# A change to a kernel

A Trainium2 kernel in raw Bass. Each change is traced through the code before it is run; then its result is given, and at the end why.

## The inputs

From the reference program:

~~~python
kernel_name = 'mk_gnn_preln_d2_gnn_r32_b66fb5'
~~~

The reference program's inputs, by name, type and shape:

~~~text
x: float32 [625, 256]
src: int32 [10625]
dst: int32 [10625]
edge_weight: float32 [10625]
L0_gnn_W0: float32 [512, 256]
L0_gnn_b0: float32 [256]
L0_gnn_W1: float32 [512, 256]
L0_gnn_b1: float32 [256]
L0_gnn_W2: float32 [512, 256]
L0_gnn_b2: float32 [256]
L0_gnn_Wf: float32 [1024, 256]
L0_gnn_bf: float32 [256]
L1_gnn_W: float32 [256, 256]
L1_gnn_bias: float32 [256]
L1_gnn_gamma: float32 [256]
L1_gnn_beta: float32 [256]
~~~

## The kernel

This version passes the check below. Parts that the changes do not touch are left out, as marked.

~~~python
from contextlib import ExitStack
import concourse.bass as bass
from concourse import mybir
F32 = mybir.dt.float32
F32R = mybir.dt.float32r
BF16 = mybir.dt.bfloat16
F16 = mybir.dt.float16
I32 = mybir.dt.int32
U8 = mybir.dt.uint8
ALU = mybir.AluOpType
ACT = mybir.ActivationFunctionType
AX = mybir.AxisListType
P = 128
NODES = 625
EDGES = 10625
D = 256
KF = D // P
LAYERS = 3
NB = 5
BLK = NODES // NB
EP = 125
TILES = EDGES // EP
PER = TILES // NB
NODES_E = NODES + 1
HALVES = ((0, 312), (312, NODES_E))
KINDS = 4
WINDOW = 28
MARGIN = 10
PRE = PER + 2
RING = 46
OH = (NB - 1) * BLK + P
SLOW = 5
STAGES = 5
LOW_AFTER = 33
HEAD_AFTER = 46
EPS = 1e-5
SCALAR_EARLY, SCALAR_LATER = (0, 6, 10), {0: (40, 43), 1: (58, 62, 66)}
SCALAR_TILES = SCALAR_EARLY + SCALAR_LATER[0] + SCALAR_LATER[1]
assert EP * TILES == EDGES and PER * NB == TILES and BLK * NB == NODES
def window_base(t):
    c, j = divmod(t, PER)
    return BLK * c + 22 * (j // 3) + 7 * (j % 3) - MARGIN
def window_pieces(r):
    out = []
    for t in range(TILES):
        base = window_base(t)
        lo, hi = max(base, BLK * r), min(base + WINDOW, BLK * (r + 1))
        if lo < hi:
            out.append((t, lo - base, lo - BLK * r, hi - lo))
    return out
def last_block(t):
    return min((window_base(t) + WINDOW - 1) // BLK, NB - 1)
class Steps:
    def __init__(self, eng, sem):
        self.eng, self.sem, self.n = eng, sem, 0
    def add(self, ins):
        self.n += 1
        ins.then_inc(self.sem, 1)
        return self.n
    def wait(self, n=None):
        self.eng.wait_ge(self.sem, self.n if n is None else n)
class Groups:
    def __init__(self, filled, banks):
        self.filled, self.banks = filled, banks
        self.index, self.bank, self.read, self.earlier = {}, {}, {}, {}
        self.last = {b: None for b in range(len(banks))}
        self.turn = 0
    def plan(self, names, read, first, banks=None):
        for i, name in enumerate(names):
            b = banks[i] if banks and banks[i] is not None else self.spare[self.turn % len(self.spare)]
            self.turn += not banks or banks[i] is None
            self.index[name] = len(self.index)
            self.bank[name], self.read[name] = self.banks[b], (read, first + i)
            self.earlier[name], self.last[b] = self.last[b], name
    def wait_free(self, eng, name):
        if self.earlier[name] is not None:
            eng.wait_ge(*self.read[self.earlier[name]])
    def wait_filled(self, eng, name):
        eng.wait_ge(self.filled, self.index[name] + 1)
def gnn_kernel(nc, x, src, dst, edge_weight, W0, b0, W1, b1, W2, b2, Wf, bf, W4, b4, gamma, beta, out):
    with ExitStack() as ctx:
        def psum(name, shape, dt):
            return ctx.enter_context(nc.psum_tensor(name, shape, dt))
        def sem(name):
            return ctx.enter_context(nc.semaphore(name))
        arena_base = (nc.sbuf_base + 31) // 32 * 32
        arena_top = [0]
        def size(shape, dt):
            n = 1
            for s in shape[1:]:
                n *= s
            return (n * {F32: 4, F32R: 4, I32: 4, BF16: 2, F16: 2}[dt] + 31) // 32 * 32
        def sb(name, shape, dt):
            t = nc.alloc_sbuf_tensor_at(name, shape, dt, offset=arena_base + arena_top[0])
            arena_top[0] += size(shape, dt)
            return t
        def overlay(start, end, specs):
            made = []
            for name, shape, dt in specs:
                made.append(nc.alloc_sbuf_tensor_at(name, shape, dt, offset=arena_base + start))
                start += size(shape, dt)
            assert start <= end, (start, end)
            return made
        ident = sb("ident", [P, P], F32)
# ... lines 105 to 121 left out
        worst = sb("worst", [1, 1], F32)
        distance = sb("distance", [EP, OH], F16)
        counts = sb("counts", [BLK, NB, NODES_E], F32R)
        weights = sb("weights", [BLK, NB, NODES], F32)
        stage = sb("stage", [BLK, STAGES, KINDS - 1, BLK], F32)
        x_in = sb("x_in", [BLK, NB, D], F32)
        bf_all = sb("bf_all", [BLK, D], F32)
        vec_rows = sb("vec_rows", [6 * KF, P], F32)
        vecs = sb("vecs", [P, 6 * KF], F32)
        stats = sb("stats", [P, NB, 6], F32)
        moments = sb("moments", [P, NB, 2], F32)
        rstd = sb("rstd", [P, NB], F32)
        scale = sb("scale", [P, KF], F32)
# ... lines 135 to 140 left out
        RAW = 3
        raw = [sb(f"raw{i}", [P, 2 * KF, D], F32) for i in range(RAW)]
        wd = [[sb(f"wd{l}_{s}", [P, KF, D], F32R) for s in ("hi", "lo")] for l in range(LAYERS)]
        wb = [[sb(f"wb{l}_{s}", [P, KF, D], F32R) for s in ("hi", "lo")] for l in range(LAYERS)]
# ... lines 145 to 170 left out
        fence = ctx.enter_context(nc.sbuf_tensor("arena", [P, arena_top[0] + 32], U8))
        bank = [psum(f"bank{i}", [P, 512], F32) for i in range(8)]
        built = [bank[i][:, :].rearrange("p (k n) -> p k n", k=KINDS) for i in range(NB)]
        edges_loaded = sem("edges_loaded")
        edge_weights_loaded = sem("edge_weights_loaded")
        vecs_loaded = sem("vecs_loaded")
        x_loaded = sem("x_loaded")
        bias_loaded = sem("bias_loaded")
        raw_loaded = [sem(f"raw_loaded{i}") for i in range(RAW)]
# ... lines 180 to 203 left out
        norm_ready = sem("norm_ready")
# ... lines 205 to 210 left out
        filled = sem("filled")
# ... lines 212 to 224 left out
        vecs_ready = sem("vecs_ready")
        xb_ready = sem("xb_ready")
# ... lines 227 to 233 left out
        out_ready = sem("out_ready")
        out_stored = sem("out_stored")
        QUADS = [(f, h) for h in range(2) for f in range(KF)]
        AGG = [(f, h) for f in range(KF) for h in range(2)]
        COUNT_COLS = ((0, BLK * (NB - 1)), (BLK * (NB - 1), NODES_E))
        TURNS = [[(r, s) for s in range(4)] for r in range(NB)] + [[(r, 4) for r in range(4)], [(4, 4)]]
        WT_TURNS = (range(0, 1), range(1, 4), range(4, len(TURNS)))
        LN_PARTS = ((0, 1), (2, 3), (4,))
        Y_GROUPS = [[(0, b) for b in range(4)], [(0, 4)], [(1, 0), (1, 1)], [(1, 2), (1, 3), (1, 4)]]
        groups = Groups(filled, bank)
        groups.spare = (5, 6, 7)
        groups.plan(["edges"], edge_cols_ready, 1)
        groups.plan(["vecs"], vecs_ready, 1)
        groups.plan(["dev"], flag_ready, 1)
        groups.plan([("h0", b) for b in range(NB)], h0_lo_ready, 1)
        groups.plan([("u", 0, b) for b in range(NB)], u_lo_ready, 1)
        groups.plan([("own", 0, q) for q in range(4)], own_ready, 1)
        groups.plan([("head", 0, b) for b in range(NB)], x1_added, 1)
        groups.plan([("cnt", 0)], count_rows_ready, 1)
        groups.spare, groups.turn = (4, 5, 6, 7), 0
        groups.plan([("z", 0, 0), ("z", 0, 1)], z_read, 1, banks=(0, 1))
        groups.plan([("cnt", 1)], count_rows_ready, 2)
# ... lines 256 to 276 left out
        LO_WF0, LO_W1, LO_W2, LO_WF1 = [(w_lo_vector, n) for n in (1, 3, 5, 6)]
        block = ctx.enter_context(nc.Block())
        @block.sync
        def _(sp):
            sp.dma_start(edge_rows_i[:, 0, :], src.rearrange("(t p) -> t p", p=EP)).then_inc(edges_loaded, 16)
            sp.dma_start(edge_rows_i[:, 1, :], dst.rearrange("(t p) -> t p", p=EP)).then_inc(edges_loaded, 16)
            for i, (slot, source, freed) in enumerate(raw_plan):
                if freed:
                    sp.wait_ge(*freed)
                sp.dma_start(raw[slot][:, 0:source.shape[1], :], source).then_inc(raw_loaded[slot], 16)
                if i == 0:
                    for k, v in enumerate((b0, b1, b2, b4, gamma, beta)):
                        sp.dma_start(vec_rows[KF * k:KF * k + KF, :],
                                     v.rearrange("(f p) -> f p", p=P)).then_inc(vecs_loaded, 16)
                    sp.dma_start(bf_all[:, :], bf.rearrange("(a d) -> a d", a=1).broadcast_to([BLK, D])).then_inc(bias_loaded, 16)
            for i, pairs in enumerate(Y_GROUPS):
                f, b = pairs[0]
                n = len(pairs)
                sp.wait_ge(out_ready, i + 1)
                sp.dma_start(out[BLK * b:BLK * (b + n), P * f:P * (f + 1)].rearrange("(b p) d -> p b d", p=BLK),
                             x_in[:, b:b + n, P * f:P * (f + 1)]).then_inc(out_stored, 16)
            sp.wait_ge(out_stored, 16 * len(Y_GROUPS))
        @block.gpsimd
        def _(pool):
            step = Steps(pool, pool_steps)
            step.add(pool.memset(ident[:, :], 0.0))
            step.wait()
            pool.affine_select(out=ident[:, :], in_=ident[:, :], compare_op=ALU.not_equal, fill=1.0,
# ... lines 305 to 318 left out
            for k in range(3):
                step.add(pool.tensor_copy(weight_parts[:, k, :], w))
                step.wait()
                if k < 2:
                    step.add(pool.tensor_tensor(weight_rest[:, k, :], w, weight_parts[:, k, :], ALU.subtract))
                    step.wait()
                    w = weight_rest[:, k, :]
            def weighted_windows(c, first=1):
                pool.wait_ge(window_ready, c + 1)
                hot = dst_hot[:, PER * c:PER * (c + 1), :, :]
                for k in range(first, KINDS):
                    part = weight_parts[:, k - 1, PER * c:PER * (c + 1)].unsqueeze(2).to_broadcast([EP, PER, WINDOW])
                    ins = pool.tensor_tensor(hot[:, :, k, :], hot[:, :, 0, :], part, ALU.mult)
                ins.then_inc(weighted_windows_ready, 1)
            def difference(l):
                r = raw[l]
                pool.wait_ge(raw_loaded[l], 16)
                pool.tensor_tensor(r[:, 0:KF, :], r[:, 0:KF, :], r[:, KF:2 * KF, :], ALU.subtract).then_inc(w_diff, 1)
            def low_part(n_hi, lo, source, hi):
                pool.wait_ge(w_hi, n_hi)
                pool.tensor_tensor(lo, source, hi.bitcast(F32), ALU.subtract).then_inc(w_lo_pool, 1)
            def sum_weights(g):
                r, s = divmod(g, NB)
                pool.wait_ge(block_copied, g + 1)
                part = stage[:, g % STAGES, :, :]
                step.add(pool.tensor_tensor(part[:, 1, :], part[:, 1, :], part[:, 2, :], ALU.add))
                step.wait()
                pool.tensor_tensor(weights[:, s, BLK * r:BLK * (r + 1)], part[:, 0, :], part[:, 1, :],
                                   ALU.add).then_inc(weights_summed, 1)
            def mask_own(l, h):
                a, e = HALVES[h]
                if l == 0:
                    pool.wait_ge(has_edge_ready, h + 1)
                for f in range(KF):
                    pool.wait_ge(own_ready, 4 * l + KF * h + f + 1)
                    pool.tensor_tensor(own[:, f, a:e], own[:, f, a:e], has_edge[:, a:e],
                                       ALU.mult).then_inc(own_masked, 1)
            difference(0)
            weighted_windows(0, first=2)
            low_part(1, wb[0][1][:, :, :], raw[0][:, KF:2 * KF, :], wb[0][0][:, :, :])
            weighted_windows(1)
            pool.wait_ge(bias_loaded, 16)
            pool.wait_ge(h0_ready, NB)
            pool.wait_ge(norm_ready, 1)
            pool.tensor_tensor(x_in[:, :, :], x_in[:, :, :],
                               bf_all[:, :].unsqueeze(1).to_broadcast([BLK, NB, D]), ALU.add).then_inc(xb_ready, 1)
            low_part(2, wd[0][1][:, :, :], raw[0][:, 0:KF, :], wd[0][0][:, :, :])
            weighted_windows(2)
            difference(1)
            difference(2)
            for g in range(NB * NB):
                sum_weights(g)
# ... lines 371 to 386 left out
        def _(dve):
            step = Steps(dve, vector_steps)
            dve.wait_ge(edges_loaded, 32)
            dve.tensor_copy(edge_rows[:, 0:2, :], edge_rows_i[:, :, :]).then_inc(edge_rows_ready, 1)
            stds = [0]
            def moments_of(b):
                step.add(dve.bn_stats(stats[0:BLK, b, :], x_in[:, b, :]))
            def variances(blocks):
                for b in blocks:
                    step.wait(step.n - len(blocks) + 1 if b == blocks[0] else None)
                    last = dve.bn_aggr(moments[0:BLK, b, :], stats[0:BLK, b, :])
                last.then_inc(variance_ready, 1)
            def scale_shift(blocks, ready):
                stds[0] += 1
                dve.wait_ge(std_ready, stds[0])
                lo, hi = blocks[0], blocks[-1] + 1
                step.add(dve.reciprocal(rstd[0:BLK, lo:hi], rstd[0:BLK, lo:hi]))
                step.wait()
                dve.scalar_tensor_tensor(out=shift[0:BLK, lo:hi], in0=moments[0:BLK, lo:hi, 0], scalar=-1.0,
                                         in1=rstd[0:BLK, lo:hi], op0=ALU.mult, op1=ALU.mult).then_inc(ready, 1)
# ... lines 407 to 414 left out
            dve.wait_ge(constants_ready, 3)
            def plain_window(c):
                hot = dst_hot[:, PER * c:PER * (c + 1), :, :]
                ids = node_id[:, 0:WINDOW].unsqueeze(1).to_broadcast([EP, PER, WINDOW])
                at = rel[:, c, :].unsqueeze(2).to_broadcast([EP, PER, WINDOW])
                dve.tensor_tensor(hot[:, :, 0, :], ids, at, ALU.is_equal).then_inc(window_ready, 1)
            def high_window(c):
                hot = dst_hot[:, PER * c:PER * (c + 1), :, :]
                dve.wait_ge(pool_steps, 2)
                dve.wait_ge(window_ready, c + 1)
                part = weight_parts[:, 0, PER * c:PER * (c + 1)].unsqueeze(2).to_broadcast([EP, PER, WINDOW])
                dve.tensor_tensor(hot[:, :, 1, :], hot[:, :, 0, :], part, ALU.mult).then_inc(high_window_ready, 1)
            def source_tile(t):
                if t not in SCALAR_TILES:
                    dve.tensor_scalar(src_hot[:, t % RING, :], node_id[:, :], edge_cols[:, 0, t:t + 1], None,
                                      ALU.is_equal).then_inc(src_hot_vector, 1)
            dve.wait_ge(x_loaded, 16)
            for b in range(NB):
                moments_of(b)
            variances(range(NB))
            plain_window(0)
            scale_shift(range(NB), norm_ready)
            groups.wait_filled(dve, "vecs")
            dve.tensor_copy(vecs[:, :], groups.bank["vecs"][:, 0:6 * KF]).then_inc(vecs_ready, 1)
            step.add(dve.tensor_scalar(dev[:, :], rel[:, :, :].rearrange("p c j -> p (c j)"),
                                       (WINDOW - 1) / 2, None, ALU.subtract))
            step.wait()
            dve.tensor_reduce(dev_max[:, :], dev[:, :], AX.X, ALU.max, apply_absolute_value=True).then_inc(dev_ready, 1)
            source_tile(1)
            groups.wait_filled(dve, "dev")
            step.add(dve.tensor_reduce(worst[:, :], groups.bank["dev"][0:1, 0:EP], AX.X, ALU.max))
            step.wait()
            dve.tensor_scalar(flag[:, :], worst[:, :], WINDOW / 2, None, ALU.is_gt).then_inc(flag_ready, 1)
            high_window(0)
            plain_window(1)
            def low_rows(name, b, n):
                dve.wait_ge(u_hi_ready, n)
                dve.tensor_tensor(u_lo[:, b, :], groups.bank[name][0:BLK, 0:D], u_hi[:, b, :].bitcast(F32),
                                  ALU.subtract).then_inc(u_lo_ready, 1)
            made = 2
            for b in range(NB):
                dve.wait_ge(h_hi_ready, b + 1)
                t2 = groups.bank[("h0", b)][:, 0:KF * BLK].rearrange("p (f n) -> p f n", f=KF)
                cols = slice(BLK * b, BLK * (b + 1))
                dve.tensor_tensor(h0_lo[:, :, cols], t2, h0_hi[:, :, cols].bitcast(F32),
                                  ALU.subtract).then_inc(h0_lo_ready, 1)
                for t in range(made, made + 1 + (b in (2, 3))):
                    source_tile(t)
                    made += 1
            plain_window(2)
            for b in range(NB):
                for t in range(made, made + 2):
                    source_tile(t)
                made += 2
                low_rows(("u", 0, b), b, b + 1)
            assert made == PRE
            plain_window(3)
            plain_window(4)
            dve.tensor_copy(ones_r[:, :], ones_f[:, :]).then_inc(ones_ready, 1)
            def low_part(n_hi, lo, source, hi):
                dve.wait_ge(w_hi, n_hi)
                dve.tensor_tensor(lo, source, hi.bitcast(F32), ALU.subtract).then_inc(w_lo_vector, 1)
            def low_parts(i):
                if i == 0:
                    low_part(3, wf01[1][:, 0:KF, :], raw[0][:, 0:KF, :], wf01[0][:, 0:KF, :])
                if i in (1, 2):
                    low_part(2 * i + 2, wb[i][1][:, :, :], raw[i][:, KF:2 * KF, :], wb[i][0][:, :, :])
                    low_part(2 * i + 3, wd[i][1][:, :, :], raw[i][:, 0:KF, :], wd[i][0][:, :, :])
                if i == 2:
                    low_part(8, wf01[1][:, KF:2 * KF, :], raw[0][:, KF:2 * KF, :], wf01[0][:, KF:2 * KF, :])
            def count_rows(i):
                a, e = COUNT_COLS[i]
                c = groups.bank[("cnt", i)][:, 0:e - a]
                if i == 0:
                    dve.wait_ge(block_built, NB * 3)
                    dve.wait_ge(weighted_windows_ready, 2)
                groups.wait_filled(dve, ("cnt", i))
                dve.tensor_scalar(has_edge[:, a:e], c, 1.0, None, ALU.min).then_inc(has_edge_ready, 1)
                dve.tensor_scalar(inv_count[:, a:e], c, 1.0, None, ALU.max).then_inc(counts_bounded, 1)
                dve.wait_ge(counts_bounded, i + 1)
                dve.reciprocal(inv_count[:, a:e], inv_count[:, a:e]).then_inc(count_rows_ready, 1)
            def add_head(l, b):
                if l == 0 and b == 0:
                    dve.wait_ge(xb_ready, 1)
                groups.wait_filled(dve, ("head", l, b))
                dve.wait_ge(x1_added, NB * (l - 1) + b + 1) if l else None
                dve.tensor_tensor(x_in[:, b, :], x_in[:, b, :], groups.bank[("head", l, b)][0:BLK, 0:D],
                                  ALU.add).then_inc(x1_added, 1)
            dve.wait_ge(flag_ready, 1)
            general = dve.value_load(flag[0:1, 0:1], min_val=0, max_val=1)
# ... lines 505 to 547 left out
            def turned(i, t):
                b, pairs = groups.bank[("wt", i)], TURNS[i]
                r, s = pairs[0]
                if len(pairs) == 1:
                    return b[0:BLK, 0:BLK], t[:, r, BLK * s:BLK * (s + 1)]
                if pairs[1][0] == r:
                    return b[0:BLK, 0:4 * BLK], t[:, r, BLK * s:BLK * (s + 4)]
                return b[0:BLK, 0:4 * BLK].rearrange("p (r n) -> p r n", r=4), t[:, r:r + 4, BLK * s:BLK * (s + 1)]
            def z_step(l, q):
                f, h = QUADS[q]
                a, e = HALVES[h]
                n = 4 * l + q + 1
                groups.wait_filled(dve, ("z", l, q))
                if l == 0 and f == 0:
                    dve.wait_ge(count_rows_ready, h + 1)
                dve.tensor_tensor(pre_t[:, f, a:e], groups.bank[("z", l, q)][:, 0:e - a], inv_count[:, a:e],
                                  ALU.mult).then_inc(z_read, 1)
                dve.wait_ge(z_read, n)
                dve.wait_ge(own_masked, n)
                dve.tensor_tensor(pre_t[:, f, a:e], pre_t[:, f, a:e], own[:, f, a:e], ALU.add).then_inc(z_ready, 1)
            def h_low(l, q):
                f, h = QUADS[q]
                a, e = HALVES[h]
                dve.wait_ge(h_hi_ready, NB + 4 * l + q + 1)
                dve.scalar_tensor_tensor(out=h_lo[l + 1][:, f, a:e], in0=pre_t[:, f, a:e], scalar=0.0,
                                         in1=h_hi[l + 1][:, f, a:e].bitcast(F32), op0=ALU.max,
                                         op1=ALU.subtract).then_inc(h_lo_ready, 1)
            def turned_low(i):
                dve.wait_ge(weights_t_hi, i + 1)
                p, lo = turned(i, weights_lo)
                dve.tensor_tensor(lo, p, turned(i, weights_hi)[1].bitcast(F32), ALU.subtract).then_inc(weights_t_lo, 1)
# ... lines 579 to 600 left out
            def h4_low(b):
                dve.wait_ge(h4_hi_ready, b + 1)
                t2 = groups.bank[("h4", b)][:, 0:KF * BLK].rearrange("p (f n) -> p f n", f=KF)
                cols = slice(BLK * b, BLK * (b + 1))
                dve.tensor_tensor(h4_lo[:, :, cols], t2, h4_hi[:, :, cols].bitcast(F32),
                                  ALU.subtract).then_inc(h4_lo_ready, 1)
            def moments_of_sum(b):
                dve.wait_ge(x1_added, NB * (LAYERS - 1) + b + 1)
                moments_of(b)
# ... lines 610 to 656 left out
            for i, pairs in enumerate(Y_GROUPS):
# ... lines 658 to 660 left out
                o = x_in[:, b:b + n, P * f:P * (f + 1)]
                dve.tensor_tensor(o, o, groups.bank[("y", i)][0:BLK, 0:P * n].rearrange("p (b d) -> p b d", b=n),
                                  ALU.add).then_inc(out_ready, 1)
        @block.scalar
        def _(act):
            act.dma_start(edge_rows[:, 2, :], edge_weight.rearrange("(t p) -> t p", p=EP)).then_inc(edge_weights_loaded, 16)
            act.dma_start(x_in[:, :, :], x.rearrange("(b p) d -> p b d", p=BLK)).then_inc(x_loaded, 16)
            copy = lambda o, i: nc.scalar.activation(o, i, ACT.Copy)
            stds = [0]
            act.wait_ge(ident_ready, 1)
            nc.scalar.activation(root_table[:, :], ident[0:1, 0:1], ACT.Sqrt)
            def root(o, variance):
                stds[0] += 1
                act.wait_ge(variance_ready, stds[0])
                nc.scalar.activation(o, variance, ACT.Sqrt, bias=eps[0:o.shape[0], :]).then_inc(std_ready, 1)
            def high_part(o, i):
                copy(o, i).then_inc(w_hi, 1)
            tiles_made = [0]
            def source_tile(t):
                if tiles_made[0]:
                    act.wait_ge(src_hot_scalar, tiles_made[0])
                tiles_made[0] += 1
                nc.scalar.activation(distance[:, :], node_id[:, :], ACT.Abs, bias=edge_cols[:, 0, t:t + 1],
                                     scale=-1.0).then_inc(distance_ready, 1)
                act.wait_ge(distance_ready, tiles_made[0])
                nc.scalar.activation(src_hot[:, t % RING, :], distance[:, :], ACT.Relu, bias=1.0,
                                     scale=-1.0).then_inc(src_hot_scalar, 1)
            def high_rows(name, b):
                groups.wait_filled(act, name)
                copy(u_hi[:, b, :], groups.bank[name][0:BLK, 0:D]).then_inc(u_hi_ready, 1)
            def own_terms(l, quads=range(4)):
                for q in quads:
                    f, h = QUADS[q]
                    a, e = HALVES[h]
                    groups.wait_filled(act, ("own", l, q))
                    if l >= 1:
                        act.wait_ge(z_ready, 4 * (l - 1) + q + 1)
                    nc.scalar.activation(own[:, f, a:e], groups.bank[("own", l, q)][:, 0:e - a], ACT.Identity,
                                         bias=vecs[:, KF * l + f:KF * l + f + 1]).then_inc(own_ready, 1)
            act.wait_ge(edge_cols_ready, 1)
            act.wait_ge(constants_ready, 3)
            source_tile(0)
            act.wait_ge(raw_loaded[0], 16)
            high_part(wb[0][0][:, :, :], raw[0][:, KF:2 * KF, :])
            def h0_high(b):
                groups.wait_filled(act, ("h0", b))
                t2 = groups.bank[("h0", b)][:, 0:KF * BLK].rearrange("p (f n) -> p f n", f=KF)
                copy(h0_hi[:, :, BLK * b:BLK * (b + 1)], t2).then_inc(h_hi_ready, 1)
            root(rstd[0:BLK, 0:NB], moments[0:BLK, 0:NB, 1])
            act.wait_ge(norm_ready, 1)
            for b in range(NB):
                nc.scalar.activation(h0[:, b, :], x_in[:, b, :], ACT.Relu, bias=shift[0:BLK, b:b + 1],
                                     scale=rstd[0:BLK, b:b + 1]).then_inc(h0_ready, 1)
                if b >= 2:
                    h0_high(b - 2)
            source_tile(6)
            h0_high(3)
            h0_high(4)
            source_tile(10)
            high_rows(("u", 0, 0), 0)
            act.wait_ge(w_diff, 1)
            high_part(wd[0][0][:, :, :], raw[0][:, 0:KF, :])
            for b in range(1, NB):
                high_rows(("u", 0, b), b)
            act.wait_ge(vecs_ready, 1)
            def copy_block(g):
                r, s = divmod(g, NB)
                act.wait_ge(block_built, g + 1)
                if g >= STAGES:
                    act.wait_ge(weights_summed, g - STAGES + 1)
                copy(counts[:, s, BLK * r:BLK * (r + 1)], built[g % NB][0:BLK, 0, 0:BLK])
                copy(stage[:, g % STAGES, :, :], built[g % NB][0:BLK, 1:KINDS, 0:BLK]).then_inc(block_copied, 1)
            for r in range(NB):
# ... lines 734 to 737 left out
                if r == 0:
                    act.wait_ge(raw_loaded[0], 32)
                    high_part(wf01[0][:, 0:KF, :], raw[0][:, 0:KF, :])
                    act.wait_ge(w_diff, 3)
# ... lines 742 to 748 left out
                if r == 2:
                    high_part(wf01[0][:, KF:2 * KF, :], raw[0][:, KF:2 * KF, :])
            act.wait_ge(raw_loaded[1], 32)
            high_part(wf23_hi[:, :, :], raw[1][:, :, :])
            def turned(i):
                b, pairs = groups.bank[("wt", i)], TURNS[i]
                r, s = pairs[0]
                if len(pairs) == 1:
                    return b[0:BLK, 0:BLK], weights_hi[:, r, BLK * s:BLK * (s + 1)]
                if pairs[1][0] == r:
                    return b[0:BLK, 0:4 * BLK], weights_hi[:, r, BLK * s:BLK * (s + 4)]
                return (b[0:BLK, 0:4 * BLK].rearrange("p (r n) -> p r n", r=4),
                        weights_hi[:, r:r + 4, BLK * s:BLK * (s + 1)])
            def turned_high(i):
                groups.wait_filled(act, ("wt", i))
                p, hi = turned(i)
                copy(hi, p).then_inc(weights_t_hi, 1)
            for l in range(LAYERS):
# ... lines 767 to 779 left out
                if l == 0:
                    act.wait_ge(raw_loaded[2], 32)
                    high_part(w4[0][:, :, :], raw[2][:, 0:KF, :])
            act.wait_ge(h_lo_ready, 4 * LAYERS)
            def h4_high(b):
                groups.wait_filled(act, ("h4", b))
                t2 = groups.bank[("h4", b)][:, 0:KF * BLK].rearrange("p (f n) -> p f n", f=KF)
                copy(h4_hi[:, :, BLK * b:BLK * (b + 1)], t2).then_inc(h4_hi_ready, 1)
            def h4_row(b):
                nc.scalar.activation(h4_rows[:, b, :], x_in[:, b, :], ACT.Relu, bias=shift[0:BLK, b:b + 1],
                                     scale=rstd[0:BLK, b:b + 1]).then_inc(h4_rows_ready, 1)
            def root4(n):
                part = LN_PARTS[n]
                root(rstd[0:BLK, part[0]:part[-1] + 1], moments[0:BLK, part[0]:part[-1] + 1, 1])
# ... lines 794 to 813 left out
                act.wait_ge(bn_ready, f + 1)
                for h, (a, e) in enumerate(HALVES):
                    e = min(e, NODES)
                    q = AGG.index((f, h))
                    nc.scalar.activation(pre_t[:, f, a:e], groups.bank[("agg", q)][:, 0:e - a], ACT.Relu,
                                         bias=shift[:, f:f + 1], scale=scale[:, f:f + 1]).then_inc(y_ready, 1)
        @block.tensor
        def _(pe):
            def three(o, lhs, rhs, start, stop):
                (lh, ll), (rh, rl) = lhs, rhs
                pe.matmul(o, lh, rh, start=start, stop=False)
                pe.matmul(o, ll, rh, start=False, stop=False)
                return pe.matmul(o, lh, rl, start=False, stop=stop)
            def fill(name):
                groups.wait_free(pe, name)
                return groups.bank[name]
            def keep_warm(n):
                for _ in range(n):
                    pe.matmul(bank[4][:, :], zeros_bf[:, :], node_id[:, 0:512], start=True, stop=True)
            pe.wait_ge(ident_ready, 1)
            pe.wait_ge(edge_rows_ready, 1)
            pe.wait_ge(edge_weights_loaded, 16)
            e3 = fill("edges")
            for v in range(3):
                ins = pe.transpose(e3[0:EP, TILES * v:TILES * (v + 1)], edge_rows[:, v, :], ident[0:TILES, 0:TILES])
            ins.then_inc(filled, 1)
            pe.wait_ge(constants_ready, 3)
            keep_warm(4)
            pe.wait_ge(vecs_loaded, 16 * 6)
            pe.transpose(fill("vecs")[:, 0:6 * KF], vec_rows[:, :], ident[0:6 * KF, 0:6 * KF]).then_inc(filled, 1)
            keep_warm(4)
            pe.wait_ge(dev_ready, 1)
            pe.transpose(fill("dev")[0:1, 0:EP], dev_max[:, :], ident[0:EP, 0:EP]).then_inc(filled, 1)
            def turn_h0(b):
                pe.wait_ge(h0_ready, b + 1)
                o = fill(("h0", b))
                for f in range(KF):
                    ins = pe.transpose(o[:, BLK * f:BLK * (f + 1)], h0[:, b, P * f:P * (f + 1)], ident[0:BLK, 0:BLK])
                ins.then_inc(filled, 1)
            def project(name, lhs, rhs, opens=True, closes=True):
                o = fill(name) if opens else groups.bank[name]
                for k in range(len(lhs)):
                    ins = three(o[0:BLK, 0:D], lhs[k], rhs[k], opens and k == 0, closes and k == len(lhs) - 1)
                if closes:
                    ins.then_inc(filled, 1)
            def feature_rows(hi, lo, b):
                return [(hi[:, k, BLK * b:BLK * (b + 1)], lo[:, k, BLK * b:BLK * (b + 1)]) for k in range(KF)]
            def neighbour_terms(l, blocks=range(NB)):
                for b in blocks:
                    if l == 0:
                        pe.wait_ge(h0_lo_ready, b + 1)
                        pe.wait_ge(*LO_WB0)
                    elif b in (0, 2):
                        pe.wait_ge(h_lo_ready, 4 * (l - 1) + (2 if b == 0 else 4))
                    project(("u", l, b), feature_rows(h_hi[l], h_lo[l], b),
                            [(wb[l][0][:, k, :], wb[l][1][:, k, :]) for k in range(KF)])
            def own_terms(l):
                for q, (f, h) in enumerate(QUADS):
                    a, e = HALVES[h]
                    o = fill(("own", l, q))
                    fc = slice(P * f, P * (f + 1))
                    for k in range(KF):
                        ins = three(o[:, 0:e - a], (wd[l][0][:, k, fc], wd[l][1][:, k, fc]),
                                    (h_hi[l][:, k, a:e], h_lo[l][:, k, a:e]), k == 0, k == KF - 1)
                    ins.then_inc(filled, 1)
            def head(l, blocks=range(NB)):
                (wh, c), (wl, _) = wf_of(l, 0), wf_of(l, 1)
                for b in blocks:
                    if l == LAYERS and b in (0, 2):
                        pe.wait_ge(h_lo_ready, 4 * (l - 1) + (2 if b == 0 else 4))
                    project(("head", min(l, LAYERS - 1), b), feature_rows(h_hi[l], h_lo[l], b),
                            [(wh[:, c + k, :], wl[:, c + k, :]) for k in range(KF)],
                            opens=(l < LAYERS), closes=(l != LAYERS - 1))
            def count_sums(i, a, e, low):
                pe.wait_ge(ones_ready, 1)
                o = groups.bank[("cnt", i)][:, a - COUNT_COLS[i][0]:e - COUNT_COLS[i][0]]
                parts = [counts, counts_lo] if low else [counts]
                pe.wait_ge(block_copied, NB * ((e - 1) // BLK + 1) if e < NODES else NB * NB)
                for part in parts:
                    for s in range(NB):
                        ins = pe.matmul(o, ones_r[:, :], part[:, s, a:e], start=(s == 0 and part is counts),
                                        stop=(s == NB - 1 and part is parts[-1]), skip_group_check=True)
                return ins
            turn_h0(0)
            turn_h0(1)
            turn_h0(2)
            keep_warm(2)
            jobs = {0: lambda: turn_h0(3), 1: lambda: turn_h0(4), 3: lambda: neighbour_terms(0, (0,)),
                    5: lambda: neighbour_terms(0, (1,)), 7: lambda: neighbour_terms(0, (2,)),
                    9: lambda: neighbour_terms(0, (3,)), 11: lambda: neighbour_terms(0, (4,))}
            def between(r):
                if r == 0:
                    pe.wait_ge(*LO_WD0)
                    own_terms(0)
                if r == 1:
                    pe.wait_ge(*LO_WF0)
                    head(0)
            pe.wait_ge(flag_ready, 1)
            general = pe.value_load(flag[0:1, 0:1], min_val=0, max_val=1)
            with pe.If(general > 0):
                for job in jobs.values():
                    job()
                pe.wait_ge(src_hot_vector, PRE - len(SCALAR_EARLY))
                pe.wait_ge(src_hot_scalar, len(SCALAR_EARLY))
                for i in range(SLOW):
                    pe.matmul(bank[0][:, 0:P], zeros_bf[:, :], zeros_bf[:, :], start=True, stop=True).then_inc(slow_slot_free, 1)
# ... lines 920 to 939 left out
                fill(("cnt", 0))
                count_sums(0, *COUNT_COLS[0], True).then_inc(filled, 1)
            with pe.Else():
                made = [0, 0]
                def wait_tile(t):
                    made[t in SCALAR_TILES] += 1
                    if t in SCALAR_TILES:
                        pe.wait_ge(src_hot_scalar, made[1])
                    else:
                        pe.wait_ge(src_hot_vector, made[0])
                    if t % PER == 0:
                        pe.wait_ge(high_window_ready, 1)
                        pe.wait_ge(weighted_windows_ready, t // PER + 1)
                seen = 0
                for r in range(NB):
                    pieces = window_pieces(r)
                    def place(s, i):
                        t, c0, n0, n = pieces[i]
                        return pe.matmul(built[s][:, :, n0:n0 + n], src_hot[:, t % RING, BLK * s:BLK * s + P],
                                         dst_hot[:, t, :, c0:c0 + n], start=(i == 0), stop=(i == len(pieces) - 1),
                                         skip_group_check=True)
# ... lines 961 to 973 left out
                    else:
                        for s in range(NB):
# ... lines 976 to 982 left out
                            if r == NB - 1 and s == 1:
                                count_sums(0, 2 * BLK, 4 * BLK, False).then_inc(filled, 1)
                    between(r)
                    if r == 2:
                        fill(("cnt", 0))
                        count_sums(0, 0, 2 * BLK, False)
            def sums(l, h):
# ... lines 990 to 1002 left out
                for k in range(NB):
                    if h == 0:
                        pe.wait_ge(u_lo_ready, NB * l + k + 1)
                    for f, q in quads:
# ... lines 1007 to 1009 left out
                        if k == NB - 1:
                            ins.then_inc(filled, 1)
            def turn_weights(indices):
                for i in indices:
                    pe.wait_ge(weights_summed, max(NB * r + s + 1 for r, s in TURNS[i]))
                    o = fill(("wt", i))
                    for n, (r, s) in enumerate(TURNS[i]):
                        ins = pe.transpose(o[0:BLK, BLK * n:BLK * (n + 1)], weights[:, s, BLK * r:BLK * (r + 1)],
                                           ident[0:BLK, 0:BLK])
                    ins.then_inc(filled, 1)
# ... lines 1020 to 1044 left out
            def turn_h4(b):
                pe.wait_ge(h4_rows_ready, b + 1)
                o = fill(("h4", b))
                for f in range(KF):
                    ins = pe.transpose(o[:, BLK * f:BLK * (f + 1)], h4_rows[:, b, P * f:P * (f + 1)], ident[0:BLK, 0:BLK])
                ins.then_inc(filled, 1)
            def product_g(b):
                pe.wait_ge(h4_lo_ready, b + 1)
                project(("g", b), feature_rows(h4_hi, h4_lo, b), [(w4[0][:, k, :], w4[1][:, k, :]) for k in range(KF)])
# ... lines 1054 to 1074 left out
_INS = ['x', 'src', 'dst', 'edge_weight', 'L0_gnn_W0', 'L0_gnn_b0', 'L0_gnn_W1', 'L0_gnn_b1', 'L0_gnn_W2', 'L0_gnn_b2',
        'L0_gnn_Wf', 'L0_gnn_bf', 'L1_gnn_W', 'L1_gnn_bias', 'L1_gnn_gamma', 'L1_gnn_beta']
def kernel(**inputs):
# ... lines 1078 to 1082 left out
    for name in _INS:
        a = _np.ascontiguousarray(inputs[name])
        arrays[f"in_{name}_dram"] = a
        args.append(nc.dram_tensor(f"in_{name}_dram", a.shape, mybir.dt.from_np(a.dtype), kind="ExternalInput").ap())
    args.append(nc.dram_tensor("out_dram", (NODES, D), F32, kind="ExternalOutput").ap())
# ... lines 1088 to 1090 left out
~~~

## The check

Each version is built for the chip and then run in the instruction-level simulator with its race detector on. The run must end, and the outputs must be finite and agree with the reference within bounds. A version can fail by a data race, a semaphore race, a deadlock, NaN or inf, wrong values, a read of memory that it has not written, or a refusal by the build. The simulator fills memory that was never written with NaN and refuses most reads of bytes that still belong to an earlier tile.

## Change 1, to the kernel above

~~~diff
--- before.py
+++ after.py
@@ -34,7 +34,8 @@
 LOW_AFTER = 33
 HEAD_AFTER = 46
 EPS = 1e-5
-SCALAR_EARLY, SCALAR_LATER = (0, 6, 10), {0: (40, 43), 1: (58, 62, 66)}
+FULL = 112
+SCALAR_EARLY, SCALAR_LATER = (0, 3, 14), {0: (40, 43), 1: (58, 62, 66)}
 SCALAR_TILES = SCALAR_EARLY + SCALAR_LATER[0] + SCALAR_LATER[1]
 assert EP * TILES == EDGES and PER * NB == TILES and BLK * NB == NODES
 def window_base(t):
@@ -125,7 +126,7 @@
         weights = sb("weights", [BLK, NB, NODES], F32)
         stage = sb("stage", [BLK, STAGES, KINDS - 1, BLK], F32)
         x_in = sb("x_in", [BLK, NB, D], F32)
-        bf_all = sb("bf_all", [BLK, D], F32)
+        bf_all = sb("bf_all", [P, D], F32)
         vec_rows = sb("vec_rows", [6 * KF, P], F32)
         vecs = sb("vecs", [P, 6 * KF], F32)
         stats = sb("stats", [P, NB, 6], F32)
@@ -243,9 +244,9 @@
         groups = Groups(filled, bank)
         groups.spare = (5, 6, 7)
         groups.plan(["edges"], edge_cols_ready, 1)
-        groups.plan(["vecs"], vecs_ready, 1)
         groups.plan(["dev"], flag_ready, 1)
         groups.plan([("h0", b) for b in range(NB)], h0_lo_ready, 1)
+        groups.plan(["vecs"], vecs_ready, 1)
         groups.plan([("u", 0, b) for b in range(NB)], u_lo_ready, 1)
         groups.plan([("own", 0, q) for q in range(4)], own_ready, 1)
         groups.plan([("head", 0, b) for b in range(NB)], x1_added, 1)
@@ -280,6 +281,7 @@
         def _(sp):
             sp.dma_start(edge_rows_i[:, 0, :], src.rearrange("(t p) -> t p", p=EP)).then_inc(edges_loaded, 16)
             sp.dma_start(edge_rows_i[:, 1, :], dst.rearrange("(t p) -> t p", p=EP)).then_inc(edges_loaded, 16)
+            sp.wait_ge(edges_loaded, 32)
             for i, (slot, source, freed) in enumerate(raw_plan):
                 if freed:
                     sp.wait_ge(*freed)
@@ -288,14 +290,14 @@
                     for k, v in enumerate((b0, b1, b2, b4, gamma, beta)):
                         sp.dma_start(vec_rows[KF * k:KF * k + KF, :],
                                      v.rearrange("(f p) -> f p", p=P)).then_inc(vecs_loaded, 16)
-                    sp.dma_start(bf_all[:, :], bf.rearrange("(a d) -> a d", a=1).broadcast_to([BLK, D])).then_inc(bias_loaded, 16)
+                    sp.dma_start(bf_all[:, :], bf.rearrange("(a d) -> a d", a=1).broadcast_to([P, D])).then_inc(bias_loaded, 16)
             for i, pairs in enumerate(Y_GROUPS):
                 f, b = pairs[0]
                 n = len(pairs)
+                to = out[BLK * b:BLK * (b + n), P * f:P * (f + 1)].rearrange("(b p) d -> p b d", p=BLK)
                 sp.wait_ge(out_ready, i + 1)
-                sp.dma_start(out[BLK * b:BLK * (b + n), P * f:P * (f + 1)].rearrange("(b p) d -> p b d", p=BLK),
-                             x_in[:, b:b + n, P * f:P * (f + 1)]).then_inc(out_stored, 16)
-            sp.wait_ge(out_stored, 16 * len(Y_GROUPS))
+                sp.dma_start(to[0:FULL], x_in[0:FULL, b:b + n, P * f:P * (f + 1)]).then_inc(out_stored, 16)
+            sp.wait_ge(out_stored, 16 * 2 * len(Y_GROUPS))
         @block.gpsimd
         def _(pool):
             step = Steps(pool, pool_steps)
@@ -353,15 +355,15 @@
                     pool.wait_ge(own_ready, 4 * l + KF * h + f + 1)
                     pool.tensor_tensor(own[:, f, a:e], own[:, f, a:e], has_edge[:, a:e],
                                        ALU.mult).then_inc(own_masked, 1)
+            weighted_windows(0, first=2)
             difference(0)
-            weighted_windows(0, first=2)
             low_part(1, wb[0][1][:, :, :], raw[0][:, KF:2 * KF, :], wb[0][0][:, :, :])
             weighted_windows(1)
             pool.wait_ge(bias_loaded, 16)
             pool.wait_ge(h0_ready, NB)
             pool.wait_ge(norm_ready, 1)
             pool.tensor_tensor(x_in[:, :, :], x_in[:, :, :],
-                               bf_all[:, :].unsqueeze(1).to_broadcast([BLK, NB, D]), ALU.add).then_inc(xb_ready, 1)
+                               bf_all[0:BLK, :].unsqueeze(1).to_broadcast([BLK, NB, D]), ALU.add).then_inc(xb_ready, 1)
             low_part(2, wd[0][1][:, :, :], raw[0][:, 0:KF, :], wd[0][0][:, :, :])
             weighted_windows(2)
             difference(1)
@@ -428,44 +430,48 @@
                 if t not in SCALAR_TILES:
                     dve.tensor_scalar(src_hot[:, t % RING, :], node_id[:, :], edge_cols[:, 0, t:t + 1], None,
                                       ALU.is_equal).then_inc(src_hot_vector, 1)
-            dve.wait_ge(x_loaded, 16)
-            for b in range(NB):
-                moments_of(b)
-            variances(range(NB))
-            plain_window(0)
-            scale_shift(range(NB), norm_ready)
-            groups.wait_filled(dve, "vecs")
-            dve.tensor_copy(vecs[:, :], groups.bank["vecs"][:, 0:6 * KF]).then_inc(vecs_ready, 1)
             step.add(dve.tensor_scalar(dev[:, :], rel[:, :, :].rearrange("p c j -> p (c j)"),
                                        (WINDOW - 1) / 2, None, ALU.subtract))
             step.wait()
             dve.tensor_reduce(dev_max[:, :], dev[:, :], AX.X, ALU.max, apply_absolute_value=True).then_inc(dev_ready, 1)
-            source_tile(1)
+            plain_window(0)
             groups.wait_filled(dve, "dev")
             step.add(dve.tensor_reduce(worst[:, :], groups.bank["dev"][0:1, 0:EP], AX.X, ALU.max))
             step.wait()
             dve.tensor_scalar(flag[:, :], worst[:, :], WINDOW / 2, None, ALU.is_gt).then_inc(flag_ready, 1)
+            source_tile(1)
             high_window(0)
+            source_tile(2)
+            dve.wait_ge(x_loaded, 32)
+            for b in range(NB):
+                moments_of(b)
+            variances(range(NB))
+            source_tile(4)
+            scale_shift(range(NB), norm_ready)
             plain_window(1)
             def low_rows(name, b, n):
                 dve.wait_ge(u_hi_ready, n)
                 dve.tensor_tensor(u_lo[:, b, :], groups.bank[name][0:BLK, 0:D], u_hi[:, b, :].bitcast(F32),
                                   ALU.subtract).then_inc(u_lo_ready, 1)
-            made = 2
+            for t in (5, 6):
+                source_tile(t)
+            made = 7
             for b in range(NB):
                 dve.wait_ge(h_hi_ready, b + 1)
                 t2 = groups.bank[("h0", b)][:, 0:KF * BLK].rearrange("p (f n) -> p f n", f=KF)
                 cols = slice(BLK * b, BLK * (b + 1))
                 dve.tensor_tensor(h0_lo[:, :, cols], t2, h0_hi[:, :, cols].bitcast(F32),
                                   ALU.subtract).then_inc(h0_lo_ready, 1)
-                for t in range(made, made + 1 + (b in (2, 3))):
+                for t in range(made, made + 1 + (b == 3)):
                     source_tile(t)
                     made += 1
+            groups.wait_filled(dve, "vecs")
+            dve.tensor_copy(vecs[:, :], groups.bank["vecs"][:, 0:6 * KF]).then_inc(vecs_ready, 1)
             plain_window(2)
             for b in range(NB):
-                for t in range(made, made + 2):
+                for t in range(made, made + 1 + (b == 0)):
                     source_tile(t)
-                made += 2
+                made += 1 + (b == 0)
                 low_rows(("u", 0, b), b, b + 1)
             assert made == PRE
             plain_window(3)
@@ -664,7 +670,9 @@
         @block.scalar
         def _(act):
             act.dma_start(edge_rows[:, 2, :], edge_weight.rearrange("(t p) -> t p", p=EP)).then_inc(edge_weights_loaded, 16)
-            act.dma_start(x_in[:, :, :], x.rearrange("(b p) d -> p b d", p=BLK)).then_inc(x_loaded, 16)
+            x_rows = x.rearrange("(b p) d -> p b d", p=BLK)
+            act.dma_start(x_in[0:FULL, :, :], x_rows[0:FULL]).then_inc(x_loaded, 16)
+            act.dma_start(x_in[FULL:BLK, :, :], x_rows[FULL:BLK]).then_inc(x_loaded, 16)
             copy = lambda o, i: nc.scalar.activation(o, i, ACT.Copy)
             stds = [0]
             act.wait_ge(ident_ready, 1)
@@ -700,23 +708,23 @@
             act.wait_ge(edge_cols_ready, 1)
             act.wait_ge(constants_ready, 3)
             source_tile(0)
-            act.wait_ge(raw_loaded[0], 16)
-            high_part(wb[0][0][:, :, :], raw[0][:, KF:2 * KF, :])
+            source_tile(3)
             def h0_high(b):
                 groups.wait_filled(act, ("h0", b))
                 t2 = groups.bank[("h0", b)][:, 0:KF * BLK].rearrange("p (f n) -> p f n", f=KF)
                 copy(h0_hi[:, :, BLK * b:BLK * (b + 1)], t2).then_inc(h_hi_ready, 1)
             root(rstd[0:BLK, 0:NB], moments[0:BLK, 0:NB, 1])
+            act.wait_ge(raw_loaded[0], 16)
+            high_part(wb[0][0][:, :, :], raw[0][:, KF:2 * KF, :])
             act.wait_ge(norm_ready, 1)
             for b in range(NB):
                 nc.scalar.activation(h0[:, b, :], x_in[:, b, :], ACT.Relu, bias=shift[0:BLK, b:b + 1],
                                      scale=rstd[0:BLK, b:b + 1]).then_inc(h0_ready, 1)
                 if b >= 2:
                     h0_high(b - 2)
-            source_tile(6)
             h0_high(3)
             h0_high(4)
-            source_tile(10)
+            source_tile(14)
             high_rows(("u", 0, 0), 0)
             act.wait_ge(w_diff, 1)
             high_part(wd[0][0][:, :, :], raw[0][:, 0:KF, :])
@@ -817,6 +825,12 @@
                     q = AGG.index((f, h))
                     nc.scalar.activation(pre_t[:, f, a:e], groups.bank[("agg", q)][:, 0:e - a], ACT.Relu,
                                          bias=shift[:, f:f + 1], scale=scale[:, f:f + 1]).then_inc(y_ready, 1)
+            for i, pairs in enumerate(Y_GROUPS):
+                f, b = pairs[0]
+                n = len(pairs)
+                to = out[BLK * b:BLK * (b + n), P * f:P * (f + 1)].rearrange("(b p) d -> p b d", p=BLK)
+                act.wait_ge(out_ready, i + 1)
+                act.dma_start(to[FULL:BLK], x_in[FULL:BLK, b:b + n, P * f:P * (f + 1)]).then_inc(out_stored, 16)
         @block.tensor
         def _(pe):
             def three(o, lhs, rhs, start, stop):
@@ -838,9 +852,6 @@
                 ins = pe.transpose(e3[0:EP, TILES * v:TILES * (v + 1)], edge_rows[:, v, :], ident[0:TILES, 0:TILES])
             ins.then_inc(filled, 1)
             pe.wait_ge(constants_ready, 3)
-            keep_warm(4)
-            pe.wait_ge(vecs_loaded, 16 * 6)
-            pe.transpose(fill("vecs")[:, 0:6 * KF], vec_rows[:, :], ident[0:6 * KF, 0:6 * KF]).then_inc(filled, 1)
             keep_warm(4)
             pe.wait_ge(dev_ready, 1)
             pe.transpose(fill("dev")[0:1, 0:EP], dev_max[:, :], ident[0:EP, 0:EP]).then_inc(filled, 1)
@@ -894,13 +905,14 @@
                         ins = pe.matmul(o, ones_r[:, :], part[:, s, a:e], start=(s == 0 and part is counts),
                                         stop=(s == NB - 1 and part is parts[-1]), skip_group_check=True)
                 return ins
-            turn_h0(0)
-            turn_h0(1)
-            turn_h0(2)
-            keep_warm(2)
-            jobs = {0: lambda: turn_h0(3), 1: lambda: turn_h0(4), 3: lambda: neighbour_terms(0, (0,)),
-                    5: lambda: neighbour_terms(0, (1,)), 7: lambda: neighbour_terms(0, (2,)),
-                    9: lambda: neighbour_terms(0, (3,)), 11: lambda: neighbour_terms(0, (4,))}
+            def turn_vecs():
+                pe.wait_ge(vecs_loaded, 16 * 6)
+                pe.transpose(fill("vecs")[:, 0:6 * KF], vec_rows[:, :], ident[0:6 * KF, 0:6 * KF]).then_inc(filled, 1)
+            jobs = {7: lambda: turn_h0(0), 8: lambda: turn_h0(1), 9: lambda: turn_h0(2), 10: lambda: turn_h0(3),
+                    11: lambda: turn_h0(4), 13: turn_vecs, 14: lambda: neighbour_terms(0, (0,)),
+                    15: lambda: neighbour_terms(0, (1,)), 16: lambda: neighbour_terms(0, (2,)),
+                    17: lambda: neighbour_terms(0, (3,)), 18: lambda: neighbour_terms(0, (4,))}
+            assert max(jobs) < len(window_pieces(0))
             def between(r):
                 if r == 0:
                     pe.wait_ge(*LO_WD0)
~~~

### Trace

1. The diff in order.
 - Constants: `FULL = 112`; early scalar tiles become 0, 3, 14.
 - `bf_all`: 125 to 128 partitions, same row bytes.
 - Groups: "vecs" is planned after the five "h0".
 - SP: a wait `edges_loaded` 32; `bf` broadcast to 128; stores cover partitions 0:112; final wait `16 * 2 * len(Y_GROUPS)`.
 - Pool: `weighted_windows(0, first=2)` precedes `difference(0)`; `bf_all[0:BLK]`.
 - DVE: dev and flag first, then statistics; `x_loaded` 32; "vecs" copy after the h0 loop; new tile schedule.
 - ACT: two loads of `x_in`, `source_tile(3)` early, `source_tile(14)`, `high_part` after `root`, four output DMAs of partitions 112:125.
 - PE: "vecs" becomes job 13, h0 jobs 7 to 11, u jobs 14 to 18; six matmuls of warming dropped.

2. Banks from `plan`, spare (5, 6, 7): edges 5, dev 6, h0 = 7, 5, 6, 7, 5, vecs 6, u = 7, 5, 6, 7, 5, own = 6, 7, 5, 6. PE fills edges, dev, h0 0..4, vecs, u 0..4, which equals index order, so `filled` thresholds 1, 2, 3..7, 8, 9..13 each name the right group. The general branch runs `jobs.values()` in the same insertion order. The number of plans is unchanged, so later banks stay put.

3. Reuse of those banks. h0 0 has no earlier tenant of bank 7. h0 1 waits `edge_cols_ready` 1. h0 2 waits `flag_ready` 1; the flag op comes after the reduce that reads the dev bank, with `step.wait()` between. h0 3 waits `h0_lo_ready` 1, h0 4 waits 2, vecs waits 3. u 0 waits 4, u 1 waits 5, u 2 waits `vecs_ready` 1. ACT's reads of h0 are covered too, since `h0_lo` waits `h_hi_ready`, b + 1. Warming writes bank 4 only, before `built[4]` on the same engine, whose matmuls complete in order.

4. Tile counts. DVE makes 1, 2, 4, 5, then 6, then `made = 7`. The h0 loop gives 7; 8; 9; 10, 11; 12. The u loop gives 13, (14 skipped); 15; 16; 17; 18. `made` ends at 19 = PRE, so the assert holds. The vector tiles up to 18 number 16, matching `PRE - len(SCALAR_EARLY)`. ACT makes 0, 3, 14 in ascending order, as `wait_tile` counts them.

5. `assert max(jobs) < len(window_pieces(0))`: tiles 0..16 have bases -10..107 and all meet block 0. Tile 17 has base 115, tile 18 base 122, tile 19 base 129. That is 19 pieces, and 18 < 19.

6. Can jobs and tiles wait on each other? Tile 7 on DVE follows `dve.wait_ge(h_hi_ready, 1)`, which needs `h0_high(0)`, which needs job 7. Likewise tile 8 needs job 8, 9 needs 9, 10 needs 10, 12 needs 11. Tile 13 follows the vecs copy, hence job 13. Tile 15 needs u 0 (job 14), 16 needs job 15, 17 job 16, 18 job 17. Scalar tile 14 follows `h0_high(4)`, job 11. If a job runs before the tile wait of its own piece, every need is met. If it ran after it, piece 7 would stop PE for ever.

7. The lines deciding that order are in the partly left out `kernel` piece loop. The printed old schedule is safe either way: tile 6 came after `h0_high(2)`, filled before the loop, and tile 13 after u 1 at job 5. No printed line shows the job after the wait, so this remains an exposure and not a finding. The exact meeting of 7 with 7 and 13 with 13 fits jobs placed first.

8. Other waits before piece 7. Tile 0 needs `high_window_ready` 1, met after `high_window(0)`, and `weighted_windows_ready` 1, which Pool now does before any raw load. Tiles 1, 2 come early; 4 follows `variances`; 5 and 6 follow `scale_shift`. That waits `std_ready` from `root`, which ACT reaches after tiles 0 and 3 only. No PE job feeds these. ACT then waits `raw_loaded[0]`, fed by SP, and `norm_ready`. Job 14 needs LO_WB0: Pool `low_part(1)` after `w_hi` 1, given by ACT's first `high_part`. Tile 17 needs `weighted_windows_ready` 2: window 1 is plain before tile 5 and Pool reaches it after that low part. No cycle shows.

9. Is `rel` safe when the `dev` op becomes its first DVE reader? The DRAIN after every DVE op does not make a same-engine read-after-write safe, as the Trainium skill's VectorE page states. The writer of `rel` and any wait behind it sit in the left-out part of `kernel`, just before `dve.wait_ge(constants_ready, 3)`. The removed neighbours were the moments with their step waits. This cannot be settled from print. `dev` itself is waited before the reduce, and `window_ready` 1 is waited in `high_window(0)`.

10. ACT tile 3: `act.wait_ge(src_hot_scalar, 1)` protects `distance`, then `distance_ready` 2 orders the second op. Slot 3 is fresh. Slots 49 and 60, taken later by DVE, depend on unseen ring guards, whose reader is PE as before.

11. `x_in` loads: two DMAs, 16 each, on one semaphore, and the sole threshold is the total, 32. The Trainium skill's DMA page warns that a partial count proves nothing; a full total does not suffer from that. Partitions 0:112 and 112:125 make up 125. ACT and Pool touch `x_in` after `norm_ready`, itself after the DVE wait.

12. Pool's bias add waits `bias_loaded`, `h0_ready` NB and `norm_ready`, so statistics and Relu reads are over. Swapping `difference(0)` moves a `raw[0]` update later; ACT's `wd` part still waits `w_diff` 1, and its first part reads only `KF:2*KF`.

13. Stores: four groups, two DMAs each, 8 × 16 = 128 = the SP wait. Both halves wait `out_ready` i + 1. The sources are disjoint partitions, the DRAM rows disjoint too. ACT issues its four after all Relu work, so no producer waits on it. DMA from ACT on SBUF and DRAM is legal.

14. `vecs`: ACT waits `vecs_ready` 1 before own terms use it as bias; no printed earlier reader exists. `vec_rows` is waited at 96 before the transpose. The arena does not grow.

15. Weighing: printed lines give consistent counts, banks and totals. The riskiest new access is the coupling of tile 7 to job 7, then the early read of `rel`; the first would be a deadlock, the second a data race. Neither is shown by a printed line, and the `assert made == PRE` and job numbers fit a consistent schedule. The riskiest fully printed access, vecs in bank 6, is closed by `groups.wait_free` on `h0_lo_ready` 3. A pass is forecast.

Verdict before the run: it passes the check (chance of passing: 71 in 100).

### Result

The version passed the check. It also gave the right result on a Trainium2 chip.

## Why change 1 passed

A near version deadlocked:

~~~text
DeadlockException: Deadlock detected!
simulate(): machine quiescent with 53 timeline(s) still parked — deadlock:
  core 0 I-139: parked on SemWait { wait: SyncWait { sync_type: semaphore, id: 137, ant_name: Some("w_lo_pool"), wait_mode: sem_ge_imm, wait_value: Some(2), wait_reg: None }, receive_overhead_ns: 0 }
  core 0 I-1676: parked on SemWait { wait: SyncWait { sync_type: semaphore, id: 139, ant_name: Some("filled"), wait_mode: sem_ge_imm, wait_value: Some(3), wait_reg: None }, receive_overhead_ns: 8 }
[cut]
~~~

From that version to this one (the hunks that bear on the fault; 4 others are left out):

~~~diff
--- before.py
+++ after.py
@@ -454,5 +454,7 @@
                 dve.tensor_tensor(u_lo[:, b, :], groups.bank[name][0:BLK, 0:D], u_hi[:, b, :].bitcast(F32),
                                   ALU.subtract).then_inc(u_lo_ready, 1)
-            made = 5
+            for t in (5, 6):
+                source_tile(t)
+            made = 7
             for b in range(NB):
                 dve.wait_ge(h_hi_ready, b + 1)
@@ -907,8 +909,9 @@
                 pe.wait_ge(vecs_loaded, 16 * 6)
                 pe.transpose(fill("vecs")[:, 0:6 * KF], vec_rows[:, :], ident[0:6 * KF, 0:6 * KF]).then_inc(filled, 1)
-            jobs = {6: lambda: turn_h0(0), 7: lambda: turn_h0(1), 8: lambda: turn_h0(2), 9: lambda: turn_h0(3),
-                    10: lambda: turn_h0(4), 11: turn_vecs, 12: lambda: neighbour_terms(0, (0,)),
-                    13: lambda: neighbour_terms(0, (1,)), 14: lambda: neighbour_terms(0, (2,)),
-                    16: lambda: neighbour_terms(0, (3,)), 17: lambda: neighbour_terms(0, (4,))}
+            jobs = {7: lambda: turn_h0(0), 8: lambda: turn_h0(1), 9: lambda: turn_h0(2), 10: lambda: turn_h0(3),
+                    11: lambda: turn_h0(4), 13: turn_vecs, 14: lambda: neighbour_terms(0, (0,)),
+                    15: lambda: neighbour_terms(0, (1,)), 16: lambda: neighbour_terms(0, (2,)),
+                    17: lambda: neighbour_terms(0, (3,)), 18: lambda: neighbour_terms(0, (4,))}
+            assert max(jobs) < len(window_pieces(0))
             def between(r):
                 if r == 0:
~~~

The easiest place to break is the loop of tiles against jobs on PE. The DVE makes tile 7 only after `dve.wait_ge(h_hi_ready, 1)`. That needs ACT's `h0_high(0)`, which needs `turn_h0(0)`. The key `7: lambda: turn_h0(0)` and the early `for t in (5, 6): source_tile(t)` keep this open: PE needs only tiles 0 to 6 before job 7. Tiles 8, 9 and 10 meet jobs 8, 9 and 10 in the same way, tile 13 meets `13: turn_vecs`, and tiles 15 to 18 need jobs 14 to 17.

The near version had `made = 5` with `6: lambda: turn_h0(0)`, so tile 5 itself waited for job 6, while PE wanted tile 5 at piece 5. How its later tiles met their jobs cannot be recounted, since its tile counts in the loops are not printed. Its message shows `filled` parked at 3. That is the index of `("h0", 0)` plus one, and its only printed waiter is `h0_high(0)`. The park on `w_lo_pool` 2 is likely downstream: Pool's `low_part(2, ...)` stands behind `h0_ready`, `norm_ready` and `w_hi` 2, and ACT gives the second `w_hi` only after its h0 copies.

The rule comes from the code: in-order engines that wait on each other need every tile before its piece, without using a later job. That a job stands before its own tile's wait is in left-out lines; the pass makes it likely.

The trace in hindsight. Step 6 decided it: it paired the tiles from 7 on, tile 11 left out, with the job each needs, and the pairs recount correctly. One false phrase: step 10, "Slots 49 and 60"; these are tiles, and `RING = 46` puts them in slots 3 and 14. Step 7 rested on the left-out piece loop and guessed that jobs are placed first; the pass supports that. Step 9's doubt about `rel` rested on left-out lines; the race detector reported nothing and the chip gave the right result, though the ordering line remains unseen. Step 10's ring guards were unseen as well.

To carry over. When tile production and job numbers on an in-order engine are rescheduled, list for each tile the latest job that its producer waits for, and check that the consuming engine runs this job before it waits for the tile; where job and piece share a number, the job must stand first.
